# A change to a kernel

A Trainium2 kernel in raw Bass. Each change is traced through the code before it is run; then its result is given, and at the end why.

## The inputs

From the reference program:

~~~python
kernel_name = 'mk_dlrm_tower_d1_rec_r8_d8b130'
~~~

The reference program's inputs, by name, type and shape:

~~~text
dense_ctx: float32 [1024, 16]
ids: int32 [1024, 24]
tbl_0: float32 [125000, 16]
tbl_1: float32 [1250, 16]
tbl_2: float32 [1000, 16]
tbl_3: float32 [1000, 16]
tbl_4: float32 [1000, 16]
tbl_5: float32 [125000, 16]
tbl_6: float32 [12500, 16]
tbl_7: float32 [1250, 16]
tbl_8: float32 [1250, 16]
tbl_9: float32 [1000, 16]
tbl_10: float32 [125000, 16]
tbl_11: float32 [12500, 16]
tbl_12: float32 [125000, 16]
tbl_13: float32 [1000, 16]
tbl_14: float32 [12500, 16]
tbl_15: float32 [1000, 16]
tbl_16: float32 [1250, 16]
tbl_17: float32 [1000, 16]
tbl_18: float32 [125000, 16]
tbl_19: float32 [1250, 16]
tbl_20: float32 [1000, 16]
tbl_21: float32 [1000, 16]
tbl_22: float32 [1250, 16]
tbl_23: float32 [1250, 16]
W_top1: float32 [208, 512]
b_top1: float32 [512]
W_top2: float32 [512, 256]
b_top2: float32 [256]
W_top3: float32 [256, 1]
L0_rec_W0: float32 [576, 64]
L0_rec_W1: float32 [1536, 64]
L0_rec_W2: float32 [1536, 64]
~~~

## The kernel

This version passes the check below.

~~~python
from contextlib import ExitStack
import concourse.bass as bass
from concourse import mybir
F32 = mybir.dt.float32
ALU = mybir.AluOpType
ACT = mybir.ActivationFunctionType
AX = mybir.AxisListType
BATCH, F, D, H, DENSE = 1024, 24, 16, 64, 16
M1, M2 = 512, 256
TILE_ROWS = 128
TILES = BATCH // TILE_ROWS
UNITS = 2 * TILES
W = 4
GROUPS = UNITS // W
ROWS_U = TILE_ROWS // 2
COLS = ROWS_U * D
HALF = COLS // 2
RB = 8
KB = HALF // 128
FR, HR = 8, 16
NI, NJ = F // FR, H // HR
NP2 = NI * NJ
J3 = F // 2 + 1
ROWS_Q = KB * RB
GQ = W * ROWS_Q
GROWS = 2 * GQ
QUARTERS = 4
ZR = 5
AS = 3
WARM = (40, 8, 8, 30)
STORES = 16 * 2
PER_SLOT = NI + NP2
def made_x1(u, i):
    return i + 1 if u == 0 else NI + PER_SLOT * (u - 1) + i + 1
def made_x2(u, n):
    return NI + PER_SLOT * u + (NI if u + 1 < UNITS else 0) + n + 1
def uses(u):
    return u // 2 + 1
def cin_tower(nc, dense_t, ids, tables, w0a, w0b, w1, w2, wt1, bt1, wt2, bt2, wt3, ident, mask, pick, out):
    x0_dram = nc.dram_tensor("x0_scratch", [TILES, F + FR, 2 * COLS], F32, kind="Internal").ap()
    ctx = ExitStack()
    with ctx:
        def sb(name, shape, dt=F32):
            return ctx.enter_context(nc.sbuf_tensor(name, shape, dt))
        def bank(name, banks=1):
            return ctx.enter_context(nc.psum_tensor(name, [128, 512 * banks], F32))
        def sem(name):
            return ctx.enter_context(nc.semaphore(name))
        ids_sb = sb("ids_sb", [128, TILES * F], mybir.dt.int32)
        id_sb = sb("id_sb", [128, 128])
        mask_sb = sb("mask_sb", [128, RB])
        pick_sb = sb("pick_sb", [128, NJ, 128])
        w0_sb = sb("w0_sb", [128, NI, H])
        w0m_sb = sb("w0m_sb", [128, NI, H])
        w0s_sb = sb("w0s_sb", [128, NI, H])
        w1_sb = sb("w1_sb", [128, NI, NJ, H])
        w2_sb = sb("w2_sb", [128, F // 2, H])
        wt1a_sb = sb("wt1a_sb", [H + DENSE, M1])
        wt1b_sb = sb("wt1b_sb", [2 * H, M1])
        wt2_sb = sb("wt2_sb", [128, M1 // 128, M2])
        wt3_sb = sb("wt3_sb", [128, M2 // 128])
        bt1_sb = sb("bt1_sb", [128, M1 // 128])
        bt2_sb = sb("bt2_sb", [128, M2 // 128])
        x0_rows = [sb(f"x0_rows{p}", [128, F * D]) for p in range(2)]
        x0_quarters = [sb(f"x0_quarters{e}", [128, COLS // QUARTERS]) for e in range(2)]
        A = [[sb(f"A{a}{i}", [128, COLS]) for i in range(NI)] for a in range(AS)]
        C = [sb(f"C{i}", [128, COLS]) for i in range(NI)]
        Z = [sb(f"Z{r}", [128, COLS]) for r in range(ZR)]
        x1_sb = [sb(f"x1_sb{e}", [128, HALF]) for e in range(2)]
        x2_sb = sb("x2_sb", [128, HALF])
        x2_rows = sb("x2_rows", [128, KB, 128])
        x0_diag = [sb(f"x0_diag{e}", [128, 2 * KB, 2 * J3, RB]) for e in range(2)]
        G = sb("G", [128, J3, GROWS])
        z1_q = sb("z1_q", [128, BATCH // 2])
        dense_y = sb("dense_y", [2 * DENSE + 1, BATCH])
        dense_sb, y_sb = dense_y[0:DENSE, :], dense_y[2 * DENSE:2 * DENSE + 1, :]
        z1_dense = sb("z1_dense", [H + DENSE, GROWS])
        z23 = sb("z23", [128, GROWS])
        h1 = [sb(f"h1_{m}", [128, GROWS]) for m in range(M1 // 128)]
        h2 = [sb(f"h2_{m}", [128, GROWS]) for m in range(M2 // 128)]
        ps_b = [bank(f"ps_b{e}", 2) for e in range(2)]
        ps_x2, ps_x1, ps_tower = bank("ps_x2"), bank("ps_x1"), bank("ps_tower")
        ps_turn = bank("ps_turn")
        ids_in = sem("ids_in")
        gathered_part = [sem(f"gathered_part{i}") for i in range(NI)]
        gathered = [sem(f"gathered{p}") for p in range(2)]
        part_stored = [sem(f"part_stored{i}") for i in range(NI)]
        x0_stored = [sem(f"x0_stored{p}") for p in range(2)]
        ident_in, mask_in, pick_in, w0_in, w1_in, tower_in = (sem(n) for n in (
            "ident_in", "mask_in", "pick_in", "w0_in", "w1_in", "tower_in"))
        A_in = [[sem(f"A_in{a}{i}") for i in range(NI)] for a in range(AS)]
        C_in = [sem(f"C_in{i}") for i in range(NI)]
        quarters_in = [sem(f"quarters_in{e}") for e in range(2)]
        y_stored = sem("y_stored")
        z_used, b_made, x2_turned, x0_turned, g_summed = (sem(n) for n in (
            "z_used", "b_made", "x2_turned", "x0_turned", "g_summed"))
        z3_summed, h1_summed, h2_summed, y_summed = (sem(n) for n in (
            "z3_summed", "h1_summed", "h2_summed", "y_summed"))
        x1_copied, x2_copied, x2r_copied, diag_ready, g_copied = (sem(n) for n in (
            "x1_copied", "x2_copied", "x2r_copied", "diag_ready", "g_copied"))
        z12_ready, z3_ready, h1_ready, h2_ready, y_ready = (sem(n) for n in (
            "z12_ready", "z3_ready", "h1_ready", "h2_ready", "y_ready"))
        z_ready, z1_ready, w0_ready, diag_fixed = (sem(n) for n in ("z_ready", "z1_ready", "w0_ready", "diag_fixed"))
        def after(engine, semaphore, count):
            if count > 0:
                engine.wait_ge(semaphore, count)
        def wait_stored(engine, t):
            if t == 0:
                for i in range(NI):
                    engine.wait_ge(part_stored[i], STORES if i == 0 else 16)
            else:
                engine.wait_ge(x0_stored[t % 2], STORES * ((t + 1) // 2))
        block = ctx.enter_context(nc.Block())
        @block.gpsimd
        def _(pool):
            pool.wait_ge(ids_in, 16)
            def gather(t, f, landed):
                pool.indirect_dma_start(
                    out=x0_rows[t % 2][:, f * D:(f + 1) * D], out_offset=None, in_=tables[f],
                    in_offset=bass.IndirectOffsetOnAxis(ap=ids_sb[:, t * F + f:t * F + f + 1], axis=0),
                ).then_inc(landed, 16)
            for f in range(F):
                gather(0, f, gathered_part[f // FR])
            for t in range(1, TILES):
                if t >= 2:
                    wait_stored(pool, t - 2)
                for f in range(F):
                    gather(t, f, gathered[t % 2])
        @block.sync
        def _(sp):
            sp.dma_start(ids_sb[:, :], ids).then_inc(ids_in, 16)
            sp.dma_start(id_sb[:, :], ident).then_inc(ident_in, 16)
            sp.dma_start(mask_sb[:, :], mask).then_inc(mask_in, 16)
            sp.dma_start(w0_sb[:, :, :], w0a).then_inc(w0_in, 16)
            sp.dma_start(w0m_sb[:, :, :], w0b).then_inc(w0_in, 16)
            sp.dma_start(pick_sb[:, :, :], pick).then_inc(pick_in, 16)
            sp.dma_start(w1_sb[:, :, :, :], w1).then_inc(w1_in, 16)
            def store_rows(t, fs, at, stored):
                n = fs.stop - fs.start
                v = x0_dram[t:t + 1, at:at + n, :].rearrange("t f (b d) -> (t b) f d", d=D)
                src = x0_rows[t % 2][:, D * fs.start:D * fs.stop].rearrange("p (f d) -> p f d", d=D)
                sp.dma_start(v, src).then_inc(stored, 16)
            def rows_of(u, at, n):
                e = u % 2
                return x0_dram[u // 2:u // 2 + 1, at:at + n, COLS * e:COLS * (e + 1)]
            def load_a(u, i):
                sp.dma_start(A[u % AS][i][:, :], rows_of(u, FR * i, FR).to_broadcast([HR, FR, COLS]))\
                    .then_inc(A_in[u % AS][i], 16)
            def load_c(u, i):
                src = rows_of(u, FR * i, HR).rearrange("t f c -> (t f) c").unsqueeze(1)
                sp.dma_start(C[i][:, :], src.to_broadcast([HR, FR, COLS])).then_inc(C_in[i], 16)
            def load_quarters(u):
                src = rows_of(u, 0, F + FR).rearrange("t f (h c) -> (t f) h c", h=QUARTERS)
                sp.dma_start(x0_quarters[u % 2][:, :], src).then_inc(quarters_in[u % 2], 16)
            for i in range(NI):
                sp.wait_ge(gathered_part[i], 16 * FR)
                store_rows(0, slice(FR * i, FR * (i + 1)), FR * i, part_stored[i])
                if i == 0:
                    store_rows(0, slice(0, FR), F, part_stored[0])
                if i == 1:
                    sp.wait_ge(part_stored[0], STORES)
                    load_a(0, 0)
                    sp.wait_ge(part_stored[1], 16)
                    load_c(0, 0)
                    load_a(0, 1)
            sp.wait_ge(part_stored[2], 16)
            load_c(0, 1)
            load_a(0, 2)
            load_c(0, 2)
            for i in range(NI):
                load_a(1, i)
            for i in range(NI):
                sp.wait_ge(z_ready, made_x1(0, i))
                load_c(1, i)
            load_quarters(0)
            load_quarters(1)
            for dst, src in ((w2_sb[:, :, :], w2), (wt1a_sb[:, :], wt1[0]), (wt1b_sb[:, :], wt1[1]),
                             (wt2_sb[:, :, :], wt2), (wt3_sb[:, :], wt3), (bt1_sb[:, :], bt1),
                             (bt2_sb[:, :], bt2), (dense_sb[:, :], dense_t)):
                sp.dma_start(dst, src).then_inc(tower_in, 16)
            for u in range(2, UNITS):
                if u % 2 == 0:
                    sp.wait_ge(gathered[u // 2 % 2], 16 * F * ((u // 2 + 1) // 2))
                    store_rows(u // 2, slice(0, F), 0, x0_stored[u // 2 % 2])
                    store_rows(u // 2, slice(0, FR), F, x0_stored[u // 2 % 2])
                    wait_stored(sp, u // 2)
                for i in range(NI):
                    sp.wait_ge(z_ready, made_x1(u - 1, i))
                    load_c(u, i)
                for i in range(NI):
                    if u >= AS:
                        sp.wait_ge(z_ready, made_x2(u - AS, NP2 - NI + i))
                    load_a(u, i)
                sp.wait_ge(x0_turned, u - 1)
                load_quarters(u)
            sp.wait_ge(y_ready, GROUPS)
            sp.dma_start(out, y_sb[:, :]).then_inc(y_stored, 16)
            sp.wait_ge(y_stored, 16)
        @block.vector
        def _(dve):
            dve.wait_ge(mask_in, 16)
            for e in range(2):
                for k in range(2 * KB):
                    nc.vector.tensor_copy(x0_diag[e][:, k, F, :], mask_sb[:, :])
                last = nc.vector.memset(x0_diag[e][:, :, F + 1, :], 0.0)
            last.then_inc(diag_fixed, 1)
            dve.wait_ge(w0_in, 32)
            nc.vector.tensor_tensor(w0s_sb[:, :, :], w0_sb[:, :, :], w0m_sb[:, :, :], ALU.add)\
                .then_inc(w0_ready, 1)
            def cross1(u, i):
                s = made_x1(u, i) - 1
                dve.wait_ge(A_in[u % AS][i], 16 * (u // AS + 1))
                dve.wait_ge(C_in[i], 16 * (u + 1))
                after(dve, z_used, s - ZR + 1)
                nc.vector.tensor_tensor(Z[s % ZR][:, :], A[u % AS][i][:, :], C[i][:, :], ALU.mult).then_inc(z_ready, 1)
            def cross2(u, n):
                s, j, i = made_x2(u, n) - 1, n // NI, n % NI
                if i == 0:
                    dve.wait_ge(b_made, NJ * u + j + 1)
                after(dve, z_used, s - ZR + 1)
                nc.vector.tensor_tensor(Z[s % ZR][:, :], A[u % AS][i][:, :], ps_b[j % 2][:, :], ALU.mult)\
                    .then_inc(z_ready, 1)
            def sum_x1(u):
                dve.wait_ge(x1_copied, u + 1)
                nc.vector.tensor_reduce(
                    z1_q[:, u * ROWS_Q:(u + 1) * ROWS_Q],
                    x1_sb[u % 2][:, :].rearrange("p (b d) -> p b d", d=D), AX.X, ALU.add)\
                    .then_inc(z1_ready, 1)
            for i in range(NI):
                cross1(0, i)
            sum_x1(0)
            for u in range(UNITS):
                if u + 1 < UNITS:
                    for i in range(NI):
                        cross1(u + 1, i)
                for n in range(NP2):
                    cross2(u, n)
                    if n == 5 and u + 1 < UNITS:
                        sum_x1(u + 1)
        def mm(out, lhsT, rhs, start=True, stop=True):
            return nc.tensor.matmul(out, lhsT, rhs, start=start, stop=stop)
        @block.tensor
        def _(pe):
            def keep_warm(n):
                for _ in range(n):
                    nc.tensor.transpose(ps_tower[:, 0:128], id_sb[:, :], id_sb[:, :])
            def cross1(u, i):
                s = made_x1(u, i) - 1
                if i == 0:
                    after(pe, x1_copied, u)
                pe.wait_ge(z_ready, s + 1)
                for q in range(2):
                    m = mm(ps_x1[H * q:H * (q + 1), :], w0s_sb[:, i, :], Z[s % ZR][:, HALF * q:HALF * (q + 1)],
                           i == 0, i == NI - 1)
                m.then_inc(z_used, 1)
            def make_b(u, j):
                if j == 0:
                    pe.wait_ge(x1_copied, u + 1)
                if j >= 2:
                    pe.wait_ge(z_ready, made_x2(u, NI * (j - 2) + NI - 1))
                elif u > 0:
                    pe.wait_ge(z_ready, made_x2(u - 1, NI * (j + 2) + NI - 1))
                for q in range(2):
                    m = mm(ps_b[j % 2][:, HALF * q:HALF * (q + 1)], pick_sb[H * q:H * (q + 1), j, :],
                           x1_sb[u % 2][H * q:H * (q + 1), :])
                m.then_inc(b_made, 1)
            def cross2(u, n):
                s, j, i = made_x2(u, n) - 1, n // NI, n % NI
                if n == 0:
                    after(pe, x2_copied, u)
                pe.wait_ge(z_ready, s + 1)
                for q in range(2):
                    m = mm(ps_x2[H * q:H * (q + 1), :], w1_sb[:, i, j, :], Z[s % ZR][:, HALF * q:HALF * (q + 1)],
                           n == 0, n == NP2 - 1)
                m.then_inc(z_used, 1)
            def turn_x2(u):
                pe.wait_ge(x2_copied, u + 1)
                pe.wait_ge(diag_ready, u + 1)
                for k in range(KB):
                    last = nc.tensor.transpose(ps_turn[:, 128 * k:128 * (k + 1)],
                                               x2_sb[:, 128 * k:128 * (k + 1)], id_sb[:, :])
                last.then_inc(x2_turned, 1)
            def turn_x0(u):
                pe.wait_ge(quarters_in[u % 2], 16 * uses(u))
                after(pe, g_copied, 2 * u)
                for k in range(2):
                    last = nc.tensor.transpose(ps_turn[:, 128 * k:128 * (k + 1)],
                                               x0_quarters[u % 2][:, 128 * k:128 * (k + 1)], id_sb[:, :])
                last.then_inc(x0_turned, 1)
            def sum_g(u, q):
                if q == 0:
                    pe.wait_ge(x2r_copied, u + 1)
                else:
                    pe.wait_ge(g_copied, 2 * u + 1)
                for k in range(KB):
                    for par in range(2):
                        last = mm(ps_turn[H * par:H * (par + 1), J3 * RB * k:J3 * RB * (k + 1)],
                                  x2_rows[:, k, H * q:H * (q + 1)],
                                  x0_diag[u % 2][:, KB * q + k, par:2 * J3:2, :])
                last.then_inc(g_summed, 1)
            def sum_z3(g, js=range(F // 2)):
                if js[0] == 0:
                    pe.wait_ge(g_copied, 2 * W * (g + 1))
                    after(pe, y_ready, g)
                for j in js:
                    for q in range(2):
                        last = mm(ps_tower[H * (1 - q):H * (2 - q), 0:GQ], w2_sb[:, j, :],
                                  G[:, j, GQ * q:GQ * (q + 1)], j == 0, j == F // 2 - 1)
                if js[-1] == F // 2 - 1:
                    last.then_inc(z3_summed, 1)
            def sum_h1(g, m, banks=(ps_tower,)):
                if m == 0:
                    pe.wait_ge(z12_ready, 4 * (g + 1))
                    pe.wait_ge(z3_ready, 2 * (g + 1))
                if m >= len(banks):
                    pe.wait_ge(h1_ready, M1 // 128 * g + m + 1 - len(banks))
                ps = banks[m % len(banks)][:, 0:GROWS]
                mm(ps, wt1a_sb[:, 128 * m:128 * (m + 1)], z1_dense[:, :], True, False)
                mm(ps, wt1b_sb[:, 128 * m:128 * (m + 1)], z23[:, :], False, True).then_inc(h1_summed, 1)
            def sum_h2(g, m, banks=(ps_tower,)):
                pe.wait_ge(h1_ready, M1 // 128 * (g + 1))
                if m >= len(banks):
                    pe.wait_ge(h2_ready, M2 // 128 * g + m + 1 - len(banks))
                for k in range(M1 // 128):
                    last = mm(banks[m % len(banks)][:, 0:GROWS], wt2_sb[:, k, 128 * m:128 * (m + 1)],
                              h1[k][:, :], k == 0, k == M1 // 128 - 1)
                last.then_inc(h2_summed, 1)
            def sum_y(g):
                pe.wait_ge(h2_ready, M2 // 128 * (g + 1))
                for k in range(M2 // 128):
                    last = mm(ps_tower[0:1, 0:GROWS], wt3_sb[:, k:k + 1], h2[k][:, :], k == 0, k == M2 // 128 - 1)
                last.then_inc(y_summed, 1)
            def tower(g, w, n):
                if w == 0 and n in (8, 9, 10):
                    at = 4 * (n - 8)
                    sum_z3(g, range(at, at + F // 6))
                if w == 1 and n in (1, 5, 8):
                    sum_h1(g, (1, 5, 8).index(n))
                if (w, n) == (2, 1):
                    sum_h1(g, 3)
                if (w, n) == (2, 8):
                    sum_h2(g, 0)
                if (w, n) == (3, 1):
                    sum_h2(g, 1)
                if (w, n) == (3, 8):
                    sum_y(g)
            def slot(u):
                g, w = u // W, u % W
                if u == W:
                    pe.wait_ge(tower_in, 16 * 8)
                make_b(u, 1)
                if u + 1 < UNITS:
                    for i in range(NI):
                        cross1(u + 1, i)
                if u > 0:
                    turn_x2(u - 1)
                for n in range(NP2):
                    cross2(u, n)
                    if n == 2:
                        make_b(u, 2)
                    if u > 0 and n in (2, 4):
                        sum_g(u - 1, n // 2 - 1)
                    if n == 5:
                        make_b(u, 3)
                    if n == 6:
                        turn_x0(u)
                    if n == 9 and u + 1 < UNITS:
                        make_b(u + 1, 0)
                    if g > 0:
                        tower(g - 1, w, n)
            pe.wait_ge(ident_in, 16)
            pe.wait_ge(part_stored[1], 16)
            keep_warm(WARM[0])
            pe.wait_ge(w0_ready, 1)
            for i in range(NI):
                cross1(0, i)
                keep_warm(WARM[1 + i])
            pe.wait_ge(pick_in, 16)
            make_b(0, 0)
            pe.wait_ge(w1_in, 16)
            pe.wait_ge(diag_fixed, 1)
            for u in range(UNITS):
                slot(u)
            turn_x2(UNITS - 1)
            for q in range(2):
                sum_g(UNITS - 1, q)
            sum_z3(GROUPS - 1)
            for m in range(M1 // 128):
                sum_h1(GROUPS - 1, m, (ps_tower, ps_x1))
            for m in range(M2 // 128):
                sum_h2(GROUPS - 1, m, (ps_tower, ps_x1))
            sum_y(GROUPS - 1)
        @block.scalar
        def _(act):
            def copy_x1(u):
                act.wait_ge(z_used, made_x1(u, NI - 1))
                if u >= 2:
                    act.wait_ge(b_made, NJ * (u - 1))
                    act.wait_ge(z1_ready, u - 1)
                nc.scalar.copy(x1_sb[u % 2][:, :], ps_x1[:, :]).then_inc(x1_copied, 1)
            def copy_x2(u):
                act.wait_ge(z_used, made_x2(u, NP2 - 1))
                after(act, x2_turned, u)
                nc.scalar.copy(x2_sb[:, :], ps_x2[:, :]).then_inc(x2_copied, 1)
            def copy_x2_rows(u):
                act.wait_ge(x2_turned, u + 1)
                after(act, g_summed, 2 * u)
                nc.scalar.copy(x2_rows[:, :, :].rearrange("p k n -> p (k n)"), ps_turn[:, :])\
                    .then_inc(x2r_copied, 1)
            def spread_x0(u):
                act.wait_ge(x0_turned, u + 1)
                after(act, g_summed, 2 * (u - 1))
                for b in range(RB):
                    last = nc.scalar.activation(
                        x0_diag[u % 2][:, :, 0:F, b].rearrange("p (h k) f -> p k h f", k=2),
                        ps_turn[:, 0:256].rearrange("p (k f h) -> p k h f", k=2, h=QUARTERS)[:, :, :, 0:F],
                        ACT.Copy, scale=mask_sb[:, b:b + 1])
                last.then_inc(diag_ready, 1)
            def copy_g(u, q):
                g, w = u // W, u % W
                act.wait_ge(g_summed, 2 * u + q + 1)
                if w == 0 and q == 0:
                    after(act, z3_summed, g)
                    after(act, z12_ready, 4 * g)
                at = GQ * q + ROWS_Q * w
                nc.scalar.copy(
                    G[:, :, at:at + ROWS_Q].rearrange("p j (k b) -> p k j b", b=RB),
                    ps_turn[:, 0:KB * J3 * RB].rearrange("p (k j b) -> p k j b", k=KB, j=J3))\
                    .then_inc(g_copied, 1)
            def copy_z12(g):
                act.wait_ge(z1_ready, W * (g + 1))
                act.wait_ge(g_copied, 2 * W * (g + 1))
                after(act, h1_summed, M1 // 128 * g)
                for q in range(2):
                    nc.scalar.copy(z1_dense[0:H, GQ * q:GQ * (q + 1)],
                                   z1_q[H * q:H * (q + 1), GQ * g:GQ * (g + 1)]).then_inc(z12_ready, 1)
                nc.scalar.copy(z1_dense[H:H + DENSE, :], dense_sb[:, GROWS * g:GROWS * (g + 1)])\
                    .then_inc(z12_ready, 1)
                nc.scalar.copy(z23[0:H, :], G[0:H, J3 - 1, :]).then_inc(z12_ready, 1)
            def copy_z3(g):
                act.wait_ge(z3_summed, g + 1)
                for q in range(2):
                    nc.scalar.copy(z23[H:2 * H, GQ * q:GQ * (q + 1)], ps_tower[H * (1 - q):H * (2 - q), 0:GQ])\
                        .then_inc(z3_ready, 1)
            def relu_h1(g, m, banks=(ps_tower,)):
                act.wait_ge(h1_summed, M1 // 128 * g + m + 1)
                if m == 0:
                    after(act, h2_summed, M2 // 128 * g)
                nc.scalar.activation(h1[m][:, :], banks[m % len(banks)][:, 0:GROWS], ACT.Relu, bias=bt1_sb[:, m:m + 1])\
                    .then_inc(h1_ready, 1)
            def relu_h2(g, m, banks=(ps_tower,)):
                act.wait_ge(h2_summed, M2 // 128 * g + m + 1)
                if m == 0:
                    after(act, y_summed, g)
                nc.scalar.activation(h2[m][:, :], banks[m % len(banks)][:, 0:GROWS], ACT.Relu, bias=bt2_sb[:, m:m + 1])\
                    .then_inc(h2_ready, 1)
            def copy_y(g):
                act.wait_ge(y_summed, g + 1)
                nc.scalar.copy(y_sb[:, GROWS * g:GROWS * (g + 1)], ps_tower[0:1, 0:GROWS]).then_inc(y_ready, 1)
            def slot(u):
                g, w = u // W, u % W
                if u == W:
                    act.wait_ge(tower_in, 16 * 8)
                towers = g > 0
                if u > 0:
                    copy_x2(u - 1)
                if u + 1 < UNITS:
                    copy_x1(u + 1)
                if u > 0:
                    copy_x2_rows(u - 1)
                if towers and w == 1:
                    relu_h1(g - 1, 0)
                if towers and w == 2:
                    relu_h1(g - 1, 3)
                if towers and w == 3:
                    relu_h2(g - 1, 1)
                if u > 0:
                    for q in range(2):
                        copy_g(u - 1, q)
                if towers and w == 0:
                    copy_z12(g - 1)
                if towers and w == 1:
                    relu_h1(g - 1, 1)
                spread_x0(u)
                if towers and w == 0:
                    copy_z3(g - 1)
                if towers and w == 1:
                    relu_h1(g - 1, 2)
                if towers and w == 2:
                    relu_h2(g - 1, 0)
                if towers and w == 3:
                    copy_y(g - 1)
            copy_x1(0)
            act.wait_ge(mask_in, 16)
            for u in range(UNITS):
                slot(u)
            copy_x2(UNITS - 1)
            copy_x2_rows(UNITS - 1)
            for q in range(2):
                copy_g(UNITS - 1, q)
            copy_z12(GROUPS - 1)
            copy_z3(GROUPS - 1)
            for m in range(M1 // 128):
                relu_h1(GROUPS - 1, m, (ps_tower, ps_x1))
            for m in range(M2 // 128):
                relu_h2(GROUPS - 1, m, (ps_tower, ps_x1))
            copy_y(GROUPS - 1)
def kernel(**inputs):
    import numpy as np
    import concourse.bacc as bacc
    from concourse import mybir as mb
    from concourse.bass_utils import run_bass_kernel_spmd
    a = {k: np.asarray(v) for k, v in inputs.items()}
    w0 = a["L0_rec_W0"].reshape(F, F, H)
    w0a = np.zeros((HR, FR, NI, H), w0.dtype)
    w0b = np.zeros((HR, FR, NI, H), w0.dtype)
    for i in range(NI):
        for g in range(HR):
            w0a[g, :, i] = w0[FR * i:FR * (i + 1), (FR * i + g) % F]
            if g >= FR:
                w0b[g, :, i] = w0[(FR * i + g) % F, FR * i:FR * (i + 1)]
    w1 = a["L0_rec_W1"].reshape(NI, FR, HR, NJ, H).transpose(2, 1, 0, 3, 4)
    w2 = a["L0_rec_W2"].reshape(F // 2, 128, H).transpose(1, 0, 2)
    wt1 = a["W_top1"]
    pick = np.tile(np.repeat(np.eye(H, dtype=np.float32).reshape(H, HR, NJ).transpose(0, 2, 1), FR, axis=2), (2, 1, 1))
    arrays = {
        "dense_t": a["dense_ctx"].reshape(GROUPS, W, 2, ROWS_Q, DENSE).transpose(4, 0, 2, 1, 3).reshape(DENSE, BATCH),
        "ids": a["ids"].reshape(TILES, 128, F).transpose(1, 0, 2).reshape(128, TILES * F),
        "w0a": w0a.reshape(128, NI, H),
        "w0b": w0b.reshape(128, NI, H),
        "w1": w1.reshape(128, NI, NJ, H),
        "w2": w2,
        "wt1_z1_dense": np.concatenate([wt1[0:H], wt1[3 * H:]], axis=0),
        "wt1_z2_z3": wt1[H:3 * H],
        "bt1": a["b_top1"].reshape(M1 // 128, 128).transpose(1, 0),
        "wt2": a["W_top2"].reshape(M1 // 128, 128, M2).transpose(1, 0, 2),
        "bt2": a["b_top2"].reshape(M2 // 128, 128).transpose(1, 0),
        "wt3": a["W_top3"].reshape(M2 // 128, 128).transpose(1, 0),
        "ident": np.eye(128, dtype=np.float32),
        "mask": np.repeat(np.eye(RB, dtype=np.float32), 128 // RB, axis=0),
        "pick": pick,
    }
    for f in range(F):
        arrays[f"tbl_{f}"] = a[f"tbl_{f}"]
    nc = bacc.Bacc("TRN2", target_bir_lowering=False, num_devices=1)
    arrays = {k: np.ascontiguousarray(v) for k, v in arrays.items()}
    ap = {k: nc.dram_tensor(k, v.shape, mb.dt.from_np(v.dtype), kind="ExternalInput").ap()
          for k, v in arrays.items()}
    out = nc.dram_tensor("y", (1, BATCH), F32, kind="ExternalOutput").ap()
    cin_tower(nc, ap["dense_t"], ap["ids"], [ap[f"tbl_{f}"] for f in range(F)], ap["w0a"], ap["w0b"],
              ap["w1"], ap["w2"], (ap["wt1_z1_dense"], ap["wt1_z2_z3"]), ap["bt1"], ap["wt2"], ap["bt2"],
              ap["wt3"], ap["ident"], ap["mask"], ap["pick"], out)
    y = run_bass_kernel_spmd(nc, [arrays], core_ids=[0]).results[0]["y"]
    return y.reshape(GROUPS, 2, W, ROWS_Q).transpose(0, 2, 1, 3).reshape(BATCH, 1)
~~~

## The check

Each version is built for the chip and then run in the instruction-level simulator with its race detector on. The run must end, and the outputs must be finite and agree with the reference within bounds. A version can fail by a data race, a semaphore race, a deadlock, NaN or inf, wrong values, a read of memory that it has not written, or a refusal by the build. The simulator fills memory that was never written with NaN and refuses most reads of bytes that still belong to an earlier tile.

## Change 1, to the kernel above

~~~diff
--- before.py
+++ after.py
@@ -47,6 +47,7 @@
         def sem(name):
             return ctx.enter_context(nc.semaphore(name))
         ids_sb = sb("ids_sb", [128, TILES * F], mybir.dt.int32)
+        ids_tile = sb("ids_tile", [128, F], mybir.dt.int32)
         id_sb = sb("id_sb", [128, 128])
         mask_sb = sb("mask_sb", [128, RB])
         pick_sb = sb("pick_sb", [128, NJ, 128])
@@ -92,6 +93,7 @@
         C_in = [sem(f"C_in{i}") for i in range(NI)]
         quarters_in = [sem(f"quarters_in{e}") for e in range(2)]
         y_stored = sem("y_stored")
+        ids_ready, gathers_begun = sem("ids_ready"), sem("gathers_begun")
         z_used, b_made, x2_turned, x0_turned, g_summed = (sem(n) for n in (
             "z_used", "b_made", "x2_turned", "x0_turned", "g_summed"))
         z3_summed, h1_summed, h2_summed, y_summed = (sem(n) for n in (
@@ -104,28 +106,27 @@
         def after(engine, semaphore, count):
             if count > 0:
                 engine.wait_ge(semaphore, count)
-        def wait_stored(engine, t):
-            if t == 0:
-                for i in range(NI):
-                    engine.wait_ge(part_stored[i], STORES if i == 0 else 16)
-            else:
-                engine.wait_ge(x0_stored[t % 2], STORES * ((t + 1) // 2))
         block = ctx.enter_context(nc.Block())
         @block.gpsimd
         def _(pool):
             pool.wait_ge(ids_in, 16)
-            def gather(t, f, landed):
+            def gather(ids_of, p, f, landed):
                 pool.indirect_dma_start(
-                    out=x0_rows[t % 2][:, f * D:(f + 1) * D], out_offset=None, in_=tables[f],
-                    in_offset=bass.IndirectOffsetOnAxis(ap=ids_sb[:, t * F + f:t * F + f + 1], axis=0),
+                    out=x0_rows[p][:, f * D:(f + 1) * D], out_offset=None, in_=tables[f],
+                    in_offset=bass.IndirectOffsetOnAxis(ap=ids_of[:, f:f + 1], axis=0),
                 ).then_inc(landed, 16)
             for f in range(F):
-                gather(0, f, gathered_part[f // FR])
-            for t in range(1, TILES):
-                if t >= 2:
-                    wait_stored(pool, t - 2)
-                for f in range(F):
-                    gather(t, f, gathered[t % 2])
+                gather(ids_sb[:, 0:F], 0, f, gathered_part[f // FR])
+            for f in range(F):
+                gather(ids_sb[:, F:2 * F], 1, f, gathered[1])
+            with pool.Fori(1, TILES // 2) as m:
+                for p in range(2):
+                    pool.wait_ge(x0_stored[p], STORES * m)
+                    pool.tensor_copy(ids_tile[:, :], ids_sb[:, bass.ds((2 * m + p) * F, F)]).then_inc(ids_ready, 1)
+                    pool.wait_ge(ids_ready, 2 * m + p - 1)
+                    pool.sem_inc(gathers_begun, 1)
+                    for f in range(F):
+                        gather(ids_tile, p, f, gathered[p])
         @block.sync
         def _(sp):
             sp.dma_start(ids_sb[:, :], ids).then_inc(ids_in, 16)
@@ -167,6 +168,7 @@
             load_c(0, 1)
             load_a(0, 2)
             load_c(0, 2)
+            sp.sem_inc(x0_stored[0], STORES)
             for i in range(NI):
                 load_a(1, i)
             for i in range(NI):
@@ -180,10 +182,11 @@
                 sp.dma_start(dst, src).then_inc(tower_in, 16)
             for u in range(2, UNITS):
                 if u % 2 == 0:
-                    sp.wait_ge(gathered[u // 2 % 2], 16 * F * ((u // 2 + 1) // 2))
-                    store_rows(u // 2, slice(0, F), 0, x0_stored[u // 2 % 2])
-                    store_rows(u // 2, slice(0, FR), F, x0_stored[u // 2 % 2])
-                    wait_stored(sp, u // 2)
+                    t = u // 2
+                    sp.wait_ge(gathered[t % 2], 16 * F * ((t + 1) // 2))
+                    store_rows(t, slice(0, F), 0, x0_stored[t % 2])
+                    store_rows(t, slice(0, FR), F, x0_stored[t % 2])
+                    sp.wait_ge(x0_stored[t % 2], STORES * (t // 2 + 1))
                 for i in range(NI):
                     sp.wait_ge(z_ready, made_x1(u - 1, i))
                     load_c(u, i)
~~~

### Trace

1. The hunks, in order.
   - `ids_tile`, [128, 24] int32, is added: 96 bytes per partition.
   - Semaphores `ids_ready` and `gathers_begun` are added.
   - `wait_stored` goes. `gather` now takes an index source, a parity, a field and a semaphore. Tiles 0 and 1 gather from slices of `ids_sb`. Tiles 2 to 7 run in `pool.Fori(1, TILES // 2)`, each copying its ids into `ids_tile` and gathering from there.
   - SP adds 32 to `x0_stored[0]` after `load_c(0, 2)`.
   - SP's wait after a store becomes `x0_stored[t % 2] >= STORES * (t // 2 + 1)`.

2. Space and shapes. The buffer adds 96 bytes, and the large buffers (A 36,864, Z 20,480, G and `x0_diag` 13,312 each, C 12,288) leave the total far below 208 KiB. The slice `ids_sb[:, bass.ds((2 * m + p) * F, F)]` starts at column 48 for m=1, p=0 and at 168 for m=3, p=1. The latter ends at 192, the width of `ids_sb`. Source and destination are both [128, 24] int32 in SBUF, which GPSIMD can access. Nothing goes out of bounds.

3. Does SP's manual 32 stand for tile 0's finished stores? Before it, SP executes `sp.wait_ge(part_stored[0], STORES)`, then `part_stored[1]` at 16 and `part_stored[2]` at 16. Those are all four stores of tile 0. The increment therefore follows full landing, and it replaces the removed three-part wait of Pool.

4. Values of `x0_stored[0]`: 32 by hand, 64 after tile 2, 96 after tile 4, 128 after tile 6. Pool waits for 32, 64, 96 at m=1, 2, 3 before refilling `x0_rows[0]` with tiles 2, 4, 6. SP waits for 64, 96, 128 at t=2, 4, 6. For `x0_stored[1]`, tile 1 gives 32, tile 3 64, tile 5 96, tile 7 128. Pool waits for 32, 64, 96 before tiles 3, 5, 7, and SP waits for 32 at t=1 up to 128 at t=7. All agree.

5. Can different increments meet one of those waits? Tile 2's stores need `gathered[0]` at 384, which needs Pool past `x0_stored[0] >= 32`, so only the hand increment meets 32. Within a tile the two stores share a semaphore, but the wait is for their joint 32. The next same-parity stores cannot start until those gathers are done. The counts have no second filler.

6. Gather counts: t=1 waits for 384 on `gathered[1]`, t=2 for 384 on `gathered[0]`, t=3 for 768, t=7 for 1536. Each parity receives 24 × 16 per tile, and tile 0 uses `gathered_part`. The last trip supplies tiles 6 and 7, matching 1152 and 1536.

7. Is the copied index row present before its gather? The copy increments `ids_ready`, and Pool waits for `2 * m + p - 1`: 1, 2 at m=1; 3, 4 at m=2; 5, 6 at m=3. One increment per copy, so each gather sees its own tile's copy landed. The Trainium skill's GPSIMD engine page requires just such a wait, because consecutive Pool instructions are no barrier between the Q7 cores. The read after write is closed.

8. `pool.sem_inc(gathers_begun, 1)` runs six times and no line waits on it. It adds no order between a gather and anything after it. It also announces the beginning of gathers, not their end.

9. Does anything protect `ids_tile` from being overwritten while earlier gathers still read it? Trip m=1, p=0 issues 24 gathers of tile 2 reading `ids_tile`, each `.then_inc(landed, 16)` on `gathered[0]`. Then p=1 executes:
   - `pool.wait_ge(x0_stored[1], STORES * m)`, which is 32;
   - `pool.tensor_copy(ids_tile[:, :], ...)`, with tile 3's ids.

   The 32 comes from tile 1's two stores. SP issues those at u=2 after `gathered[1] >= 384`. Neither line depends on tile 2's gathers. Pool itself does not wait on `gathered[0]` anywhere.

10. Could the queue supply the order? The gathers are SWDGE transfers. On the Trainium skill's DMA page, a pair of Q7 cores generates the descriptors, and completion is known only from the full semaphore increment. The GPSIMD page says a core starts instruction N+1 when its own share of N is done, while other cores still work. A core not generating descriptors may write its 16 partitions of `ids_tile` while the generating cores still read tile 2's offsets there. Issue order on Pool therefore does not establish the write after read. The skill does not say that a gather's offset operand is consumed at issue. If it is, the copy would come after it in the simulator.

11. Other trips. Going from p=1 of m=1 to p=0 of m=2, Pool waits for `x0_stored[0] >= 64`, which is tile 2 stored. That says nothing of tile 3's gathers, which still read `ids_tile`. At m=3, p=1, the wait for 96 is tile 5 stored, while tile 6's gathers use the buffer. Every one of the five overwrites lacks the order. The earlier kernel never overwrote `ids_sb`, so it had no such hazard.

12. Is there a cycle? Pool's wait for tile 3 needs only tile 1's store; SP's wait for tile 2 needs Pool's already issued gathers. Tile 4 needs tile 2 stored. No wait points forward, so the run can proceed.

13. Weighing. The `x0_stored` renumbering, `ids_ready` counts and `x0_rows` reuse all hold. The one open access is the copy into the single `ids_tile` against the previous tile's 24 gathers. The first is the copy for tile 3 at m=1, p=1. The forecast is a data race there. The remaining doubt is whether the offset read is treated as finished when Pool issues the gather, in which case Pool's order suffices.

Verdict before the run: it fails with a data race (chance of passing: 40 in 100).

### Result

The version failed with a data race.

~~~text
RaceCondition: Single-core race (core 0)
WRITE(ids_tile) without proper synchronization with prior op READ(ids_tile) that updates gathered0 to 16, but this WRITE only waited on gathered0 >= 0.
Prior Instruction I-220 :  PL DMACopy out=[dt.float32@x0_rows0_set:[[384, 128], [1, 16]]] in=[dt.float32@tbl_0_set:[[16, 125000], [1, 16]], dt.int32@ids_tile_set:[[24, 128], [1, 1]], R[Pool_last_index_218]] queue=qPoolDynamic mode=Copy oob_is_err=True cce_op=AluOpType.bypass single_packet=False ant_dge_precooked=False  update:S[gathered0]+=16
Current Instruction I-291 :  PL TensorCopy out=[dt.int32@ids_tile_set:[[24, 128], [1, 24]]] in=[dt.int32@ids_sb_set:R[Pool_tmp_298][[192, 128], [1, 24]]]  update:S[ids_ready]++1
~~~

## Trying a fix

Step 9 found this fault, and step 11 its repeats. I-220 is tile 2's field 0 gather, the first to raise gathered0, to 16; I-291 is tile 3's tensor_copy at m=1, p=1. "Only waited on gathered0 >= 0" is Pool's missing wait on gathered[0].

~~~diff
--- before.py
+++ after.py
@@ -123,4 +123,5 @@
                 for p in range(2):
                     pool.wait_ge(x0_stored[p], STORES * m)
+                    pool.wait_ge(gathered[1 - p], 16 * F * m)
                     pool.tensor_copy(ids_tile[:, :], ids_sb[:, bass.ds((2 * m + p) * F, F)]).then_inc(ids_ready, 1)
                     pool.wait_ge(ids_ready, 2 * m + p - 1)
~~~

Before tile 2m + p is copied, the previous tile has the other parity and brings its semaphore to 384 * m: tiles 2 to 2m on gathered[0], or tiles 1 to 2m - 1 on gathered[1]. All six copies then follow the reads. Those gathers are already issued, so no cycle arises, and later increments come after the wait. The remaining risk is a hidden fault in later trips, which the first run did not reach. Chance of passing: 90 in 100.

The patched version passed the check.

The run confirms that a wait on the previous tile's parity closes the race and that no other fault shows in the simulator; the patched version was not run on a chip. It cures the fault by real order and keeps the single `ids_tile` and the loop. It gives up overlap between one tile's gathers and the next tile's. At m=1, p=0 the added wait is more than needed, since tile 1 gathers from `ids_sb`.

## Why change 1 failed

The deciding rule, taken from the message, is that a gather's read of its offsets lasts until something implying the gather's completion, such as a wait for its completion increment, has been passed. Issue from the same engine does not end it. Before the change the gathers read `ids_sb`, which is loaded once and never overwritten, so no such wait was needed.

The Trainium skill's GPSIMD page denies that consecutive Pool instructions are a barrier between Q7 cores, so a chip could meet this fault too; no run here shows whether it does.

The trace in hindsight. Step 9 decided it. Step 10 left one question open, whether the offsets are "consumed at issue"; the result settles that for the checker: they are not. Step 11's later overwrites have no separate message, but lack the same order. Steps 4 to 7, on the `x0_stored`, gather and `ids_ready` counts, agree with the patched version, which keeps those lines and passed.

To carry over. When a loop stages gather offsets in a reused buffer, check that each overwrite waits on something implying the completion of the gathers that last read that very buffer. A wait for the stores of a tile before that one, as on `x0_stored[p]` here, does not, even when copy and gathers are issued from one engine.
